# A change to a kernel

A Trainium2 kernel in Tile for eight cores. Each change is traced through the code before it is run; then its result is given, and at the end why.

## The inputs

From the reference program:

~~~python
kernel_name = 'mk_recurrent_d1_jaxref_r8_0c49fc'
~~~

The reference program's inputs, by name, type and shape, before any split over the cores:

~~~text
L0_attn_x: bfloat16 [2, 512, 512]
L0_attn_wq_a: bfloat16 [192, 512]
L0_attn_q_norm_w: bfloat16 [192]
L0_attn_wq_b: bfloat16 [6144, 192]
L0_attn_wkv_a: bfloat16 [128, 512]
L0_attn_kv_norm_w: bfloat16 [64]
L0_attn_wkv_b: bfloat16 [8192, 64]
L0_attn_wo: bfloat16 [512, 4096]
L0_ffn_W_base: bfloat16 [512, 512]
L0_ffn_b_base: bfloat16 [512]
L0_ffn_W_router: bfloat16 [8, 512]
L0_ffn_lora_A: bfloat16 [8, 16, 512]
L0_ffn_lora_B: bfloat16 [8, 512, 16]
~~~

## The kernel

This version passes the check below. Parts that the changes do not touch are left out, as marked.

~~~python
import random
import ml_dtypes
import numpy as np
from concourse import bass, mybir
from concourse.libnrt import (TRN2_NUM_CORES_PER_NODE, PhysicalAddress, get_dma_mask_from_physical,
                              logical_to_physical_core_id)
BF = mybir.dt.bfloat16
F32 = mybir.dt.float32
ALU = mybir.AluOpType
ACTF = mybir.ActivationFunctionType
AX = mybir.AxisListType
NEG = -1.0e30
SCALE = float(192.0 ** -0.5)
def input_shard_spec():
    g = ("core_b", "hbm")
    h = ("core_b", "hbm", "core_a")
    return {
        "L0_attn_x": ("core_a", g, None),
        "L0_attn_wq_b": (h, None),
        "L0_attn_wkv_b": (h, None),
        "L0_attn_wo": (None, h),
    }
def xfer(mask, dpa, sem, src, dst):
    return bass.RemoteDMATransfer(dma_engine_mask=mask, srcs=[src],
                                  dsts=[bass.Dst(dst, rid=dpa.rid, pnc=dpa.pnc, write_sem=sem)])
def consts():
    bf = ml_dtypes.bfloat16
    perm = np.zeros((128, 256), np.float32)
    for half, base in ((0, 0), (1, 64)):
        for c in range(64):
            src = 2 * c if c < 32 else 2 * (c - 32) + 1
            perm[base + src, half * 64 + c] = 1.0
            swc = (c + 32) % 64
            perm[base + src, 128 + half * 64 + swc] = 1.0
    s = np.arange(128)
    mask = np.where(s[None, :] <= s[:, None], 0.0, NEG).astype(np.float32)
# ... lines 37 to 39 left out
    cosT = np.tile(cos.T, (4, 1))
    sinT = np.tile(np.concatenate([-sin.T, sin.T], 0), (2, 1))
    rope_k = np.concatenate([cos, cos, -sin, sin], 1).reshape(512, 128).astype(bf)
    a = np.concatenate([perm, mask], 1).astype(bf)
    b = np.concatenate([cosT, sinT], 1).astype(bf)
    return a, b, rope_k
class Plan:
    HOP = {"PE": 0.20, "ACT": 0.16, "DVE": 0.16, "POOL": 0.12, "X": 0.0}
    GATED = ("PE", "ACT", "DVE")
    def __init__(self, free, slots):
        self.free, self.slots, self.tasks = dict(free), dict(slots), []
    def buf(self, tag):
        return {"tag": tag, "users": [], "tile": None, "held": False}
    def add(self, engines, rank, deps, fn, bufs=(), lag=0.0, hold=0.0, gate=False):
        t = {"eng": list(engines.items()), "rank": rank, "deps": [d for d in deps if d is not None], "fn": fn, "bufs": bufs, "lag": lag, "hold": hold,
             "n": len(self.tasks), "gate": gate, "end": None, "by": None}
        for b in bufs:
            b["users"].append(t)
        self.tasks.append(t)
        return t
    def at(self, time):
        return {"end": time, "by": "X", "lag": 0.0, "n": None}
    def prepare(self):
        tasks = self.tasks
        self.deps = [[d["n"] for d in t["deps"] if d["n"] is not None] for t in tasks]
        self.base = [max([d["end"] for d in t["deps"] if d["n"] is None], default=0.0) for t in tasks]
        self.succ = [[] for _ in tasks]
        for n, ds in enumerate(self.deps):
            for d in ds:
                self.succ[d].append(n)
        bufs = []
# ... lines 71 to 74 left out
        self.bufs = bufs
# ... lines 76 to 82 left out
    def schedule(self, prio):
# ... lines 84 to 89 left out
        end, by = [None] * len(tasks), [None] * len(tasks)
        wait = [len(d) for d in self.deps]
        todo = [n for n in range(len(tasks)) if not wait[n]]
        gate = 0.0
        order = []
        while todo:
            cand, first = [], 1e9
            for n in todo:
# ... lines 98 to 109 left out
                for e, dur in t["eng"]:
                    r = max(self.base[n], slot, free[e], gate if t["gate"] else 0.0)
                    for d in self.deps[n]:
                        r = max(r, end[d] + ((0.0 if e == "PE" else 0.13) if by[d] == e else hop[by[d]]) + tasks[d]["lag"] + t["hold"])
                    if best is None or r + dur < best[0] + best[1]:
# ... lines 115 to 117 left out
            if not cand:
                return None
            (start, dur, e), n = min((c for c in cand if c[0][0] <= first + 0.12), key=lambda c: prio[c[1]])
            t = tasks[n]
# ... lines 122 to 143 left out
        if len(order) < len(tasks):
            return None
        return max(end), order
    def run(self, tries):
        self.prepare()
        rng = random.Random(1)
        best = None
        for prio in ([t["rank"] for t in self.tasks], [-x for x in self.tail]):
            got = self.schedule(prio)
            print("PLANTRY", got and got[0])
            if got and (best is None or got[0] < best[0]):
                best = (got[0], got[1], prio)
        for k in range(tries):
            prio = list(best[2])
            scale = rng.choice((0.3, 1.0, 3.0))
            if rng.random() < 0.5:
                prio = [p + (rng.gauss(0, scale) if rng.random() < 0.1 else 0.0) for p in prio]
            else:
                at = rng.randrange(len(prio))
                for n in range(at, min(len(prio), at + rng.randrange(1, 12))):
                    prio[n] += rng.choice((-1, 1)) * scale
            got = self.schedule(prio)
            if got and got[0] <= best[0]:
                best = (got[0], got[1], prio)
        print("PLANBEST", best[0])
        for _, _, n, e in sorted(best[1], key=lambda o: o[:2]):
            self.tasks[n]["fn"](e)
def kernel(tc, ins, outs):
    nc = tc.nc
    NODE = TRN2_NUM_CORES_PER_NODE
    POOL = mybir.EngineType.Pool
# ... lines 175 to 179 left out
    out = outs[0]
    c_pm, c_rope, c_k = consts()
    pm_d = nc.inline_tensor(c_pm, name="pm_d")
    rope_d = nc.inline_tensor(c_rope, name="rope_d")
    ropek_d = nc.inline_tensor(c_k, name="ropek_d")
    with tc.sbuf_pool(name="sb", bufs=1) as sb, tc.sbuf_pool(name="wk", bufs=3) as wk, \
            tc.psum_pool(name="ps", bufs=2) as ps:
        T = lambda shape, dt, name: sb.tile(shape, dt, name=name)
        xs = T([128, 512], BF, "xs")
        wqa = T([96, 2, 512], BF, "wqa")
        wkva = T([128, 512], BF, "wkva")
        wla = T([128, 512], BF, "wla")
        wr = T([8, 512], BF, "wr")
        ropek = T([128, 128], BF, "ropek")
        kvw = T([128, 64], BF, "kvw")
        qnw_b = T([96, 2], BF, "qnw_b")
        pm = T([128, 384], BF, "pm")
        wkvs = T([128, 4, 2, 64], BF, "wkvs")
        wnope = T([128, 4, 192], BF, "wnope")
        wpe = T([128, 2, 192], BF, "wpe")
        rope = T([128, 1024], BF, "rope")
        won = T([128, 4, 512], BF, "won")
        wb = T([128, 4, 512], BF, "wb")
        lb = T([128, 4, 8, 16], BF, "lb")
        bB = T([128, 512], BF, "bB")
        nc.sync.dma_start(out=xs[:], in_=x[:, :])
        nc.sync.dma_start(out=wqa[:], in_=wq_a[:, :].rearrange("(k p) d -> p k d", p=96))
        nc.sync.dma_start(out=wkva[:], in_=wkv_a[:, :])
        pid = nc.sync.partition_id()
        tokblk = nc.sync.snap((pid % 4) * 128)
        nc.sync.dma_start(out=ropek[:], in_=ropek_d[bass.ds(tokblk, 128), :])
        nc.sync.dma_start(out=kvw[:], in_=kv_norm_w[:].partition_broadcast(128))
        nc.sync.dma_start(out=wla[:], in_=lora_A[:, :, :].rearrange("e r d -> (e r) d"))
        nc.sync.dma_start(out=wr[:], in_=W_router[:, :])
        nc.sync.dma_start(out=wkvs[:], in_=wkv_b[:, :].rearrange("(h d) c -> d h c", d=128).rearrange("d (h two) c -> d h two c", two=2))
        wqv = wq_b[:, :].rearrange("(h d) r -> d h r", d=192)
        nc.sync.dma_start(out=wnope[:], in_=wqv[0:128])
        nc.sync.dma_start(out=pm[:], in_=pm_d[:, :])
        nc.sync.dma_start(out=qnw_b[:], in_=q_norm_w[:].rearrange("(k p) -> p k", p=96))
        wqp = wq_b[:, :].rearrange("(p two d) r -> two d p r", two=2, d=192)
        nc.sync.dma_start(out=wpe[0:64], in_=wqp[0, 128:192])
        nc.sync.dma_start(out=wpe[64:128], in_=wqp[1, 128:192])
        nc.sync.dma_start(out=rope[:], in_=rope_d[:, :])
        def late_loads():
            nc.vector.memset(won[0:1, 0, 0:1], 0.0)
            nc.sync.dma_start(out=won[:], in_=wo[:, :].rearrange("(n p) v -> p n v", p=128))
        def ffn_loads():
            nc.scalar.copy(wb[0:1, 0, 0:1], ones[0:1, 0:1])
            nc.scalar.copy(lb[0:1, :, 0, 0:1], ones[0:1, 0:4].unsqueeze(2))
            nc.scalar.copy(bB[0:1, 0:1], ones[0:1, 0:1])
            nc.sync.dma_start(out=wb[:], in_=W_base[:, :].rearrange("(n p) d -> p n d", p=128))
            for n in range(4):
                nc.sync.dma_start(out=lb[:, n], in_=lora_B[:, n * 128:(n + 1) * 128, :].rearrange("e o r -> o e r"))
            nc.sync.dma_start(out=bB[:], in_=b_base[:].partition_broadcast(128))
        perm, mask = pm[:, 0:256], pm[:, 256:384]
        cosT, sinT = rope[:, 0:512], rope[:, 512:1024]
        wkn = lambda h: wkvs[:, h, 0, :]
        wv = lambda h: wkvs[:, h, 1, :]
        ones = T([128, 128], BF, "ones")
        ident = T([128, 128], BF, "ident")
        mhalf = T([128, 2], F32, "mhalf")
        tri = T([128, 128], BF, "tri")
        QTs = T([96, 2, 128], BF, "QTs")
        KCs = T([128, 194], BF, "KCs")
        wrm = T([128, 512], BF, "wrm")
        nc.vector.memset(wrm[:], 0.0)
        nc.vector.memset(KCs[:, 192:194], 1.0)
        with tc.manual_schedule(engines={POOL}):
            nc.gpsimd.memset(ones[:], 1.0)
            nc.gpsimd.affine_select(ident[:], ones[:], pattern=[[-1, 128]], base=0, channel_multiplier=1,
                                    compare_op=ALU.is_equal, fill=0.0)
            nc.gpsimd.memset(mhalf[:], -0.5)
            nc.gpsimd.affine_select(tri[:], ones[:], pattern=[[1, 128]], base=0, channel_multiplier=-1,
                                    compare_op=ALU.is_ge, fill=0.0)
        QTa = T([96, 4, 2, 128], BF, "QTa")
        KCa = T([128, 4, 194], BF, "KCa")
        gxr = T([128, 4, 2, 128], BF, "gxr")
        W1b = T([96, 2, 2, 384], BF, "W1b")
        wvob = T([128, 2, 512], BF, "wvob")
        rec = [T([128, 4, 128], BF, f"rec{i}") for i in range(4)]
        fin = [T([128, 2, 512], BF, f"fin{i}") for i in range(4)]
        with tc.manual_schedule(engines={POOL}):
            for i in range(4):
                nc.gpsimd.memset(fin[i][:], 0.0)
        def F(shape, dt):
            return ps.tile(shape, dt, name="F", tag="F", bufs=1)
        def S():
            return ps.tile([128, 512], F32, name="S", tag="S", bufs=4)
        sems_n = 13
        cc_cm = tc.collective(replica_groups=[list(range(8))],
                              shared_outs=[QTa[:], KCa[:], gxr[:], W1b[:], wvob[:]] + [r[:] for r in rec] + [f[:] for f in fin], sems=sems_n)
        with cc_cm as cc:
            sQ, sK, sG = cc.sems[0:3]
            srec, sfin = cc.sems[3:7], cc.sems[7:11]
            sW, sV = cc.sems[11:13]
            def arms():
                for arm in tc.SwitchCoreId([POOL], n=512):
                    me = arm.logical % 8
                    base = arm.logical - me
                    phys = lambda r: logical_to_physical_core_id((base + r) % NODE, arm.node_id_4, trn_type="TRN2")
                    yield arm, me, phys
            def to_group(sem, src, dst):
                for arm, me, phys in arms():
                    cc.remote_dma_fused([xfer(0xF << (4 * d), PhysicalAddress.from_phys(phys(me - me % 4 + d)), sem.sem,
                                              src(d), dst(me % 4)) for d in range(4)])
            def to_partner(sem, src, dst):
                for arm, me, phys in arms():
                    mate = phys((me + 4) % 8)
                    full = get_dma_mask_from_physical(phys(me), mate)
                    bits = [k for k in range(16) if (full >> k) & 1][:8]
                    assert len(bits) == 8
                    cc.remote_dma_fused([xfer(sum(1 << k for k in bits), PhysicalAddress.from_phys(mate), sem.sem, src, dst)])
            st = T([128, 6], F32, "st")
            mv = T([128, 2], F32, "mv")
            nmean = T([128, 1], F32, "nmean")
            ve = T([128, 1], F32, "ve")
            eps = T([128, 1], F32, "eps")
            rstd = T([128, 1], F32, "rstd")
            xc = T([128, 512], BF, "xc")
            xT = T([128, 4, 128], BF, "xT")
            xcT = T([128, 4, 128], BF, "xcT")
            wc = [T([128, 320], BF, f"wc{k}") for k in range(4)]
            wcl = T([128, 4, 136], BF, "wcl")
            jq = T([128, 192], BF, "jq")
            ss = T([128, 2], F32, "ss")
            kt = T([128, 64], BF, "kt")
            t1 = T([128, 2, 32], F32, "t1")
            t2 = T([128, 2, 32], F32, "t2")
            rr = T([128, 2], F32, "rr")
            qn = T([128, 192], BF, "qn")
            lh = T([128, 128], BF, "lh")
            qnw = T([96, 2], F32, "qnw")
            W1 = T([96, 2, 2, 384], BF, "W1")
            rows = [(wqa[:, 0, :], 0, 96), (wqa[:, 1, :], 96, 96), (wkva[:], 192, 128)]
            def absorb_k():
                pa = S()
                for k in range(2):
                    for h in range(4):
                        nc.tensor.matmul(pa[0:96, k * 256 + h * 64:k * 256 + h * 64 + 64], lhsT=wnope[:, h, k * 96:(k + 1) * 96],
                                         rhs=wkn(h), start=True, stop=True)
                return pa
            def absorb_pe(k):
                pb = ps.tile([128, 512], F32, name="O" if k else "PT", tag="PT" if k == 0 else "O", bufs=k + 1)
                for p in range(2):
                    nc.tensor.matmul(pb[0:96, p * 256:(p + 1) * 256], lhsT=wpe[:, p, k * 96:(k + 1) * 96], rhs=perm,
                                     start=True, stop=True)
                return pb
            def put_k(pa):
                for k in range(2):
                    nc.vector.tensor_scalar(W1[:, k, :, 0:128], pa[0:96, k * 256:k * 256 + 256].rearrange("p (a b) -> p a b", a=2),
                                            qnw[:, k:k + 1], None, op0=ALU.mult)
            def put_pe(k, pb):
                nc.scalar.mul(W1[:, k, :, 128:384], pb[0:96, :].rearrange("p (a b) -> p a b", a=2), qnw[:, k:k + 1])
            with tc.manual_schedule(engines={mybir.EngineType.PE, mybir.EngineType.Activation, mybir.EngineType.DVE, POOL}):
                pw_ = ps.tile([128, 256], F32, name="O", tag="O", bufs=2)
                for k in range(11):
                    nc.tensor.matmul(pw_[:], lhsT=wrm[:, 0:128], rhs=wrm[:, 0:256], start=True, stop=True)
                nc.vector.bn_stats(st[:], xs[:])
                nc.vector.bn_aggr(mv[:], st[:])
                nc.vector.tensor_scalar(xc[:], xs[:], mv[:, 0:1], None, op0=ALU.subtract)
                nc.vector.tensor_scalar(ve[:], mv[:, 1:2], 1e-5, None, op0=ALU.add)
                nc.gpsimd.tensor_tensor(rstd[:], ve[:], mhalf[:, 0:1], op=ALU.pow)
                nc.vector.tensor_scalar(nmean[:], mv[:, 0:1], -1.0, None, op0=ALU.mult)
                nc.vector.tensor_scalar(eps[:], ve[:], 1e-6, None, op0=ALU.mult)
                def fill(n, cols=256):
                    for _ in range(n):
                        nc.tensor.matmul(pw_[:, 0:cols], lhsT=wrm[:, 0:128], rhs=wrm[:, 0:cols], start=True, stop=True)
                pts = [ps.tile([128, 320], BF, name="S", tag="S", bufs=4) for k in range(4)]
                for group in (rows[0:2], rows[2:3]):
                    for k in range(4):
                        for src, c0, n in group:
                            nc.tensor.transpose(pts[k][:, c0:c0 + n], src[:, k * 128:(k + 1) * 128], ident[0:n, 0:n])
                px = F([128, 4, 128], BF)
                for k in range(4):
                    nc.tensor.transpose(px[:, k, :], xc[:, k * 128:(k + 1) * 128], ident[:])
# ... lines 355 to 366 left out
                ptl = ps.tile([128, 4, 136], BF, name="PT", tag="PT", bufs=1)
# ... lines 368 to 403 left out
                fill(4)
                for arm, me, phys in arms():
                    trs = []
                    for d in range(4):
                        dpa = PhysicalAddress.from_phys(phys(me - me % 4 + d))
                        trs.append(xfer(0x3 << (4 * d), dpa, sQ.sem, QTs[:].rearrange("p a b -> p (a b)"),
                                        QTa[:, me % 4].rearrange("p a b -> p (a b)")))
                        trs.append(xfer(0xC << (4 * d), dpa, sK.sem, KCs[:], KCa[:, me % 4]))
                    cc.remote_dma_fused(trs)
                g = Plan(free={"PE": 10.3, "ACT": 10.3, "DVE": 9.5, "POOL": 9.5},
                         slots={"S": [10.2] * 4, "PT": [10.2] * 1, "O": [10.2], "F": [10.2]})
                PEC = 0.000513
                def ptile(b, shape, dt):
                    b["tile"] = ps.tile(shape, dt, name=b["tag"], tag=b["tag"], bufs={"S": 4, "PT": 1, "O": 2, "F": 1}[b["tag"]])
                    return b["tile"]
                def engine(e):
                    return {"DVE": nc.vector, "POOL": nc.gpsimd}[e]
                def copy(e, out, in_):
                    nc.scalar.copy(out, in_) if e == "ACT" else engine(e).tensor_copy(out, in_)
                xQ, xK = g.at(11.65), g.at(11.65)
                cc.wait_inc(sQ, 8, acquire=[QTa[:]])
                cc.wait_inc(sK, 8, acquire=[KCa[:]])
                t_k = g.add({"DVE": 0.78}, -100, [], lambda e: put_k(pa))
                bpb = {"tag": "O", "users": [], "tile": None, "held": True}
                t_pe = g.add({"ACT": 1.1}, -99, [], lambda e: (put_pe(1, pb1), ffn_loads()), bufs=[bpb])
                t_w = g.add({"POOL": 1.0}, -98, [t_k, t_pe],
                            lambda e: (to_partner(sW, W1[:].rearrange("p a b c -> p (a b c)"), W1b[:].rearrange("p a b c -> p (a b c)")),
                                       cc.wait_inc(sW, 8, acquire=[W1b[:]])), lag=1.8)
                wvo = T([128, 2, 512], BF, "wvo")
                wots = [T([128, 2, 512], BF, f"wot{p}") for p in range(2)]
                tv = []
                for p in range(2):
                    bt, bw = g.buf("PT"), g.buf("F")
                    def wo_t(e, p=p, bt=bt):
                        pt = ptile(bt, [128, 2, 512], BF)
                        for q in range(2):
                            for n in range(4):
                                h = 2 * p + q
                                nc.tensor.transpose(pt[:, q, n * 128:(n + 1) * 128], won[:, n, h * 128:(h + 1) * 128], ident[:])
                    def wo_m(e, p=p, bw=bw):
                        pw = ptile(bw, [128, 512], F32)
                        for q in range(2):
                            nc.tensor.matmul(pw[q * 64:(q + 1) * 64, :], lhsT=wv(2 * p + q), rhs=wots[p][:, q, :], start=True, stop=True)
                    a = g.add({"PE": 0.53}, 1.15 + p, [g.at(13.2)], wo_t, bufs=[bt])
                    b = g.add({"DVE": 0.6, "ACT": 0.904}, 1.16 + p, [a], lambda e, p=p, bt=bt: copy(e, wots[p][:], bt["tile"][:]), bufs=[bt])
                    c = g.add({"PE": 0.75}, 2.5 + p, [b], wo_m, bufs=[bw])
                    tv.append(g.add({"DVE": 0.6, "ACT": 0.478}, 2.6 + p, [c], lambda e, p=p, bw=bw: copy(e, wvo[:, p, :], bw["tile"][:]), bufs=[bw]))
                t_v = g.add({"POOL": 1.0}, 5, tv + [t_w],
                            lambda e: (to_partner(sV, wvo[:].rearrange("p a b -> p (a b)"), wvob[:].rearrange("p a b -> p (a b)")),
                                       cc.wait_inc(sV, 8, acquire=[wvob[:]])), lag=1.8)
                qT = [T([128, 2, 512], BF, f"qT{p}") for p in range(4)]
                q_ready = {}
                def query(p, rank, src):
                    parts = {}
                    for o in (1, 2, 0):
                        b = g.buf("S")
                        def mm(e, o=o, b=b):
                            dst = ptile(b, [128, 512], F32)
                            for k in range(2):
                                nc.tensor.matmul(dst[:].rearrange("p (a b) -> p a b", a=4),
                                                 lhsT=(W1 if p < 2 else W1b)[:, k, p % 2, o * 128:(o + 1) * 128],
                                                 rhs=QTa[:, :, k, :], start=(k == 0), stop=(k == 1))
                        parts[o] = (g.add({"PE": 1024 * PEC}, rank + 0.01 * (o or 3), src, mm, bufs=[b]), b)
                    ty = T([128, 512], BF, f"ty{p}")
                    tz = T([128, 512], BF, f"tz{p}")
                    def rot(e, dst, b, tab):
                        nc.vector.tensor_tensor(dst[:], b["tile"][:], tab, op=ALU.mult)
                    ry = g.add({"DVE": 0.602}, rank + 0.1, [parts[1][0]], lambda e: rot(e, ty, parts[1][1], cosT), bufs=[parts[1][1]])
                    rz = g.add({"DVE": 0.602}, rank + 0.11, [parts[2][0]], lambda e: rot(e, tz, parts[2][1], sinT), bufs=[parts[2][1]])
                    bx = parts[0][1]
                    for q in range(2):
                        lo, hi = q * 64, q * 64 + 64
                        cx = g.add({"ACT": 0.478, "DVE": 0.6}, rank + 0.2 + 0.01 * q, [parts[0][0]],
                                   lambda e, q=q, lo=lo, hi=hi: copy(e, qT[p][0:64, q, :], bx["tile"][lo:hi, :]), bufs=[bx])
                        ad = g.add({"DVE": 0.335}, rank + 0.2 + 0.01 * q, [ry, rz],
                                   lambda e, q=q, lo=lo, hi=hi: engine(e).tensor_tensor(qT[p][64:128, q, :], ty[lo:hi, :], tz[lo:hi, :], op=ALU.add))
                        q_ready[2 * p + q] = [cx, ad]
                part = [T([128, 512], BF, f"part{i}") for i in range(4)]
                sec = T([128, 4, 128], BF, "sec")
                gx = T([128, 4, 2, 128], BF, "gx")
                pv_done, pos = {}, {}
                state = {"rank": 0.0}
                def unit(i, heads):
                    r = state["rank"]
                    state["rank"] += 1.0
                    nb, n = i + 1, len(heads)
                    nk = nb * 128
                    bs, bt = g.buf("S"), g.buf("PT")
                    nm = T([128, n], F32, f"nm{i}_{heads[0]}")
                    P = wk.tile([128, n, nk], BF, name="P", bufs=5)
                    PT = wk.tile([128, n, nb, 128], BF, name="PTs", bufs=4)
                    def f_s(e):
                        s = ptile(bs, [128, 512], F32)
                        for a, h in enumerate(heads):
                            o = a * nk
                            nc.tensor.matmul(s[:, o:o + nk].rearrange("p (a b) -> p a b", a=nb), lhsT=qT[h // 2][:, h % 2, i * 128:(i + 1) * 128],
                                             rhs=KCa[:, 0:nb, 0:128], start=True, stop=False)
                            nc.tensor.matmul(s[:, o + i * 128:o + nk], lhsT=ident[:], rhs=mask, start=False, stop=True)
                    def f_max(e):
                        nc.vector.tensor_reduce(nm[:], bs["tile"][:, 0:n * nk].rearrange("p (a b) -> p a b", a=n), axis=AX.X, op=ALU.max, negate=True)
                    def f_exp(e):
                        for a in range(n):
                            nc.scalar.activation(P[:, a, :], bs["tile"][:, a * nk:(a + 1) * nk], ACTF.Exp, bias=nm[:, a:a + 1], scale=1.0)
                    def f_t(e):
                        pt = ptile(bt, [128, n, nb, 128], BF)
                        for a in range(n):
                            for t in range(nb):
                                nc.tensor.transpose(pt[:, a, t, :], P[:, a, t * 128:(t + 1) * 128], ident[:])
                    def f_pv(e):
                        for a, h in enumerate(heads):
                            if pos[i, h // 4]["tile"] is None:
                                ptile(pos[i, h // 4], [128, 4, 65], F32)
                            O = pos[i, h // 4]["tile"]
                            for t in range(nb):
                                nc.tensor.matmul(O[:, h % 4, :], lhsT=PT[:, a, t, :], rhs=KCa[:, t, 128:193], start=(t == 0), stop=(t == i))
                    need = sum((q_ready[h] for h in heads), []) + [xK]
                    a1 = g.add({"PE": n * (nk + 128) * PEC}, r + 0.5, need, f_s, bufs=[bs])
                    a2 = g.add({"DVE": n * nk / 960 + 0.07}, r + 0.4, [a1], f_max, bufs=[bs])
                    a3 = g.add({"ACT": n * (nk * 0.000833 + 0.146)}, r + 0.3, [a2], f_exp, bufs=[bs])
                    a4 = g.add({"PE": n * nk * PEC}, r + 0.2, [a3], f_t, bufs=[bt])
                    a5 = g.add({"DVE": n * nk * 0.00052 + 0.07, "ACT": n * nk * 0.000833 + 0.055}, r + 0.1, [a4],
                               lambda e: copy(e, PT[:], bt["tile"][:]), bufs=[bt])
                    grp = heads[0] // 4
# ... lines 527 to 529 left out
                    pv_done.setdefault((i, grp), []).append(a6)
                    return r
                def unit_t(i, heads):
                    r = state["rank"]
                    state["rank"] += 1.0
                    nb, n = i + 1, len(heads)
                    per = 4 // n
                    PT = wk.tile([128, nb, n, 128], BF, name=f"PX{n}", bufs=4)
                    need = sum((q_ready[h] for h in heads), []) + [xK]
                    done = []
                    for t0 in range(0, nb, per):
                        ts = list(range(t0, min(nb, t0 + per)))
                        bs = g.buf("S")
                        def f_s(e, ts=ts, bs=bs):
                            s = ptile(bs, [128, 512], F32)
                            for a, t in enumerate(ts):
                                for c in range(0, n, 2):
                                    o = (a * n + c) * 128
                                    dst = s[:, o:o + 256].rearrange("p (a b) -> p a b", a=2)
                                    nc.tensor.matmul(dst, lhsT=KCa[:, t, 0:128], rhs=qT[heads[c] // 2][:, :, i * 128:(i + 1) * 128],
                                                     start=True, stop=True)
                        def f_exp(e, ts=ts, bs=bs):
                            m = len(ts) * n * 128
                            nc.scalar.activation(PT[:, ts[0]:ts[-1] + 1].rearrange("p a b c -> p (a b c)"), bs["tile"][:, 0:m], ACTF.Exp)
# ... lines 554 to 556 left out
                    def f_cut(e):
                        if e == "DVE":
                            nc.vector.tensor_tensor(PT[:, i], PT[:, i], tri[:].unsqueeze(1).to_broadcast([128, n, 128]), op=ALU.mult)
                        else:
                            nc.gpsimd.affine_select(PT[:, i], PT[:, i], pattern=[[0, n], [1, 128]], base=0, channel_multiplier=-1,
                                                    compare_op=ALU.is_ge, fill=0.0)
                    done.append(g.add({"DVE": n * 128 * 0.00052 + 0.07, "POOL": n * 128 * 0.00186}, r + 0.2, [done[-1]], f_cut))
                    def f_pv(e):
                        for a, h in enumerate(heads):
                            if pos[i, h // 4]["tile"] is None:
                                ptile(pos[i, h // 4], [128, 4, 65], F32)
                            O = pos[i, h // 4]["tile"]
                            for t in range(nb):
                                nc.tensor.matmul(O[:, h % 4, :], lhsT=PT[:, t, a, :], rhs=KCa[:, t, 128:193], start=(t == 0), stop=(t == i))
# ... lines 571 to 574 left out
                    pv_done.setdefault((i, grp), []).append(a6)
                    return r
                RI = T([128, 4, 2, 4], F32, "RI")
                normed, parted = {}, {}
# ... lines 579 to 583 left out
                foT = T([128, 4, 128], BF, "fb_oT")
                def check(blocks, r):
                    lo, n = min(blocks), 8 * len(blocks)
                    cl = T([128, n], F32, f"cl{lo}")
                    goodb = T([128, 1], BF, f"goodb{lo}")
                    flag = T([1, 1], mybir.dt.int32, f"flag{lo}")
                    b, bf_ = g.buf("S"), g.buf("F")
                    def test(e):
                        ri = RI[:, lo:lo + len(blocks)].rearrange("p a b c -> p (a b c)")
                        nc.vector.tensor_scalar(cl[:], ri, 1e-30, 1e30, op0=ALU.max, op1=ALU.min)
                        nc.vector.scalar_tensor_tensor(cl[:], cl[:], 1.0, ri, op0=ALU.mult, op1=ALU.is_equal, accum_out=goodb[:])
                    a = g.add({"DVE": 0.45}, r, sum((normed[i] for i in blocks), []), test)
                    a = g.add({"PE": 0.1}, r, [a], lambda e: nc.tensor.matmul(ptile(b, [128, 512], F32)[0:1, 0:1], lhsT=goodb[:], rhs=ones[:, 0:1],
                                                                          start=True, stop=True), bufs=[b])
                    a = g.add({"DVE": 0.1}, r, [a], lambda e: nc.vector.tensor_copy(flag[:], b["tile"][0:1, 0:1]), bufs=[b])
                    return g.add({"PE": 0.1}, r, [a] + [parted[i] for i in blocks] + [t_v], lambda e: fallback(blocks, flag), bufs=[bf_], hold=0.5, gate=True)
                def fallback(blocks, flag):
                    v = nc.values_load(flag[0:1, 0:1], engines=[mybir.EngineType.PE, mybir.EngineType.Activation, mybir.EngineType.DVE])
                    f = lambda shape, dt: ps.tile(shape, dt, name="F", tag="F", bufs=1)
                    with tc.If(v < 128 * 8 * len(blocks)):
                        for i in blocks:
                            nb = i + 1
                            nk = nb * 128
# ... lines 607 to 630 left out
                def finish_block(i, r):
                    oT = T([128, 4, 128], BF, f"oT{i}")
                    es = []
                    for grp in range(2):
# ... lines 635 to 637 left out
                        def norm(e, bo=bo, ri=ri, on=on):
                            nc.vector.reciprocal(ri, bo["tile"][:, :, 64])
                            nc.vector.tensor_tensor(on[:], bo["tile"][:, :, 0:64], ri.unsqueeze(2).to_broadcast([128, 4, 64]), op=ALU.mult)
                        def tr(e, on=on, bf_=bf_):
                            po = ptile(bf_, [128, 2, 128], BF)
                            for a in range(2):
                                nc.tensor.transpose(po[:, a, :], on[:, 2 * a:2 * a + 2, :].rearrange("p a b -> p (a b)"), ident[:])
                        rr_ = r[grp] - 0.5
                        n1 = g.add({"DVE": 0.55}, rr_, pv_done[i, grp], norm, bufs=[bo])
                        normed.setdefault(i, []).append(n1)
                        n2 = g.add({"PE": 0.132}, rr_, [n1], tr, bufs=[bf_])
                        es.append(g.add({"ACT": 0.264, "DVE": 0.198}, rr_, [n2],
                                        lambda e, grp=grp, bf_=bf_: copy(e, oT[:, 2 * grp:2 * grp + 2, :], bf_["tile"][:]), bufs=[bf_]))
                    bp = g.buf("S")
                    def proj(e):
                        pp = ptile(bp, [128, 512], F32)
                        for a in range(4):
                            nc.tensor.matmul(pp[:], lhsT=oT[:, a, :], rhs=(wvo if a < 2 else wvob)[:, a % 2, :], start=(a == 0), stop=(a == 3))
                    p1 = g.add({"PE": 4 * 512 * PEC}, r[1], es + [t_v], proj, bufs=[bp])
                    p2 = g.add({"ACT": 0.478, "DVE": 0.6}, r[1], [p1], lambda e: copy(e, part[i][:], bp["tile"][:]), bufs=[bp])
                    parted[i] = p2
                    def send(e):
                        to_group(srec[i], lambda d: part[i][:, d * 128:(d + 1) * 128], lambda m: rec[i][:, m, :])
                        cc.wait_inc(srec[i], 16, acquire=[rec[i][:]])
                    return lambda dep: g.add({"POOL": 1.0}, r[1], [p2, dep], send, lag=1.2)
                def ffn(rt, r):
                    wbt = T([128, 4, 512], BF, "wbt")
                    lbt = T([128, 512], BF, "lbt")
                    late = g.at(18.0)
                    ev = []
                    for k in range(5):
                        b = g.buf("PT")
                        def tr(e, k=k, b=b):
                            pt = ptile(b, [128, 512], BF)
                            for n in range(4):
                                src = wb[:, n, k * 128:(k + 1) * 128] if k < 4 else lb[:, n].rearrange("o e r -> o (e r)")
                                nc.tensor.transpose(pt[:, n * 128:(n + 1) * 128], src, ident[:])
                        def evac(e, k=k, b=b):
                            if k < 4:
                                copy(e, wbt[:, k, :], b["tile"][:])
                            else:
                                nc.scalar.mul(lbt[:], b["tile"][:], 2.0)
                        a = g.add({"PE": 512 * PEC}, r + 0.1 * k, [late], tr, bufs=[b])
                        ev.append(g.add({"ACT": 0.478, "DVE": 0.335} if k < 4 else {"ACT": 0.478}, r + 0.1 * k, [a], evac, bufs=[b]))
                    bx, bl = g.buf("PT"), g.buf("PT")
                    lg = T([128, 8], F32, "lg")
                    cs8 = T([128, 8], F32, "cs8")
                    mx = T([128, 8], F32, "mx")
                    ng = T([128, 1], F32, "ng")
                    ex = T([128, 8], F32, "ex")
                    me = T([128, 8], F32, "me")
                    dn = T([128, 1], F32, "dn")
                    rd = T([128, 1], F32, "rd")
                    hw = T([128, 128], BF, "hw")
                    hwT = T([128, 128], BF, "hwT")
                    def xtr(e):
                        px = ptile(bx, [128, 4, 128], BF)
                        for k in range(4):
                            nc.tensor.transpose(px[:, k, :], xs[:, k * 128:(k + 1) * 128], ident[:])
                    def logits(e):
                        pl = ptile(bl, [128, 2, 8], F32)
                        for k in range(4):
                            nc.tensor.matmul(pl[:, 0, :], lhsT=ones[:], rhs=wcl[:, k, 128:136], start=(k == 0), stop=(k == 3))
                        for k in range(4):
                            nc.tensor.matmul(pl[:, 1, :], lhsT=xT[:, k, :], rhs=wcl[:, k, 128:136], start=(k == 0), stop=(k == 3))
                    def top(e):
                        pl = bl["tile"]
                        nc.vector.tensor_copy(cs8[:], pl[:, 0, :])
                        nc.vector.scalar_tensor_tensor(lg[:], cs8[:], nmean[:], pl[:, 1, :], op0=ALU.mult, op1=ALU.add)
                        nc.vector.max(mx[:], lg[:])
                        nc.vector.tensor_scalar(ng[:], mx[:, 0:1], rstd[:], -1.0, op0=ALU.mult, op1=ALU.mult)
                    def gate(e):
                        nc.vector.scalar_tensor_tensor(me[:], lg[:], mx[:, 1:2], ex[:], op0=ALU.is_ge, op1=ALU.mult, accum_out=dn[:])
                        nc.vector.reciprocal(rd[:], dn[:])
                        nc.vector.scalar_tensor_tensor(hw[:].rearrange("p (e r) -> p e r", e=8), lh[:].rearrange("p (e r) -> p e r", e=8), rd[:],
                                                       me[:].unsqueeze(2).to_broadcast([128, 8, 16]), op0=ALU.mult, op1=ALU.mult)
                    a = g.add({"PE": 0.27}, rt, [], xtr, bufs=[bx])
                    a = g.add({"ACT": 0.478, "DVE": 0.335}, rt, [a], lambda e: copy(e, xT[:], bx["tile"][:]), bufs=[bx])
                    a = g.add({"PE": 0.3}, rt, [a], logits, bufs=[bl])
                    a = g.add({"DVE": 0.6}, rt, [a], top, bufs=[bl])
                    a = g.add({"ACT": 0.29}, rt, [a], lambda e: nc.scalar.activation(ex[:], lg[:], ACTF.Exp, bias=ng[:], scale=rstd[:]))
                    a = g.add({"DVE": 0.7}, rt, [a], gate)
                    bh = g.buf("PT")
                    a = g.add({"PE": 0.07}, rt, [a], lambda e: nc.tensor.transpose(ptile(bh, [128, 128], BF)[:], hw[:], ident[:]), bufs=[bh])
                    hwt = g.add({"ACT": 0.16, "DVE": 0.132}, rt, [a], lambda e: copy(e, hwT[:], bh["tile"][:]), bufs=[bh])
                    bg = g.buf("PT")
                    z = T([128, 512], F32, "z")
                    th = T([128, 512], F32, "th")
                    def base(e):
                        pg = ptile(bg, [128, 512], F32)
                        for k in range(4):
                            nc.tensor.matmul(pg[:], lhsT=xcT[:, k, :], rhs=wbt[:, k, :], start=(k == 0), stop=False)
                        nc.tensor.matmul(pg[:], lhsT=hwT[:], rhs=lbt[:], start=False, stop=True)
                    def out_g(e):
                        nc.vector.scalar_tensor_tensor(gx[:, :, 0, :], th[:].rearrange("p (d c) -> p d c", d=4), 1.0,
                                                       z[:].rearrange("p (d c) -> p d c", d=4), op0=ALU.add, op1=ALU.mult)
                    a = g.add({"PE": 5 * 512 * PEC}, r + 1, ev + [hwt], base, bufs=[bg])
                    a = g.add({"DVE": 0.6}, r + 1, [a], lambda e: nc.vector.scalar_tensor_tensor(z[:], bg["tile"][:], rstd[:], bB[:], op0=ALU.mult, op1=ALU.add), bufs=[bg])
                    a = g.add({"ACT": 0.52}, r + 1, [a], lambda e: nc.scalar.activation(th[:], z[:], ACTF.Tanh, scale=0.5))
                    a = g.add({"DVE": 0.6}, r + 1, [a], out_g)
                    c = g.add({"POOL": 0.55}, r, [], lambda e: nc.gpsimd.tensor_copy(gx[:, :, 1, :], xs[:].rearrange("p (d c) -> p d c", d=4)))
                    def send(e):
                        to_group(sG, lambda d: gx[:, d].rearrange("p a b -> p (a b)"), lambda m: gxr[:, m].rearrange("p a b -> p (a b)"))
                        cc.wait_inc(sG, 16, acquire=[gxr[:]])
                    return g.add({"POOL": 1.0}, r + 1, [a, c], send, lag=1.2)
                def to_rank0(i, blocks):
                    for arm, me, phys in arms():
                        full = get_dma_mask_from_physical(phys(me), phys(0))
                        bits = [k for k in range(16) if (full >> k) & 1][-4:]
                        cc.remote_dma_fused([xfer(sum(1 << k for k in bits), PhysicalAddress.from_phys(phys(0)), sfin[i].sem,
                                                  sec[:, i, :], fin[i][:, me // 4, me % 4 * 128:me % 4 * 128 + 128])])
                        if me == 0:
                            for b in blocks:
                                cc.wait_inc(sfin[b], 32, acquire=[fin[b][:]])
                def combine(i, r, deps, after=None, blocks=()):
                    tb = T([128, 128], F32, f"tb{i}")
                    b = g.buf("S")
                    def total(e):
                        t = ptile(b, [128, 512], F32)
                        for m in range(4):
                            nc.tensor.matmul(t[:, 0:128], lhsT=ident[:], rhs=rec[i][:, m, :], start=(m == 0), stop=(m == 3))
                    def f(e):
                        nc.vector.scalar_tensor_tensor(tb[:], b["tile"][:, 0:128], 0.5, gxr[:, i, 0, :], op0=ALU.mult, op1=ALU.mult)
                        nc.vector.tensor_tensor(sec[:, i, :], tb[:], gxr[:, i, 1, :], op=ALU.add)
                    a = g.add({"PE": 512 * PEC}, r, deps, total, bufs=[b])
                    a = g.add({"DVE": 0.54}, r, [a], f, bufs=[b])
                    return g.add({"POOL": 1.5}, r, [a, after], lambda e: to_rank0(i, blocks))
                query(0, 0.0, [t_k, t_pe, xQ])
                query(1, 1.0, [t_k, t_pe, xQ])
                rs = []
                for p in range(4):
                    if p in (1, 2):
                        query(1 + p, state["rank"] + 0.9, [t_w])
                    rs.append(unit_t(3, [2 * p, 2 * p + 1]))
                t_g = ffn(1.12, rs[1] + 0.95)
                send3 = finish_block(3, [rs[1] + 1, rs[3] + 1])
                rs3 = rs
                rs = [unit_t(2, list(range(4 * k, 4 * k + 4))) for k in range(2)]
                ok3 = check([3], rs3[3] + 1)
                s3 = send3(ok3)
                send2 = finish_block(2, [rs[0] + 1, rs[1] + 1])
                rs0 = [unit(0, list(range(4 * k, 4 * k + 4))) for k in range(2)]
                ok2 = check([2], rs[1] + 1)
                send0 = finish_block(0, [rs0[0] + 1, rs0[1] + 1])
                rs = [unit_t(1, list(range(4 * k, 4 * k + 4))) for k in range(2)]
                send1 = finish_block(1, [rs[0] + 1, rs[1] + 1])
                s2 = send2(ok2)
                ok1 = check([1], rs[1] + 0.4)
                s0, s1 = send0(None), send1(ok1)
                combine(3, state["rank"], [s3, t_g])
                combine(2, state["rank"] + 0.1, [s2, t_g])
                combine(0, state["rank"] + 2.0, [s0, t_g], after=s1)
                combine(1, state["rank"] + 3.0, [s1, t_g], blocks=[3, 2, 0, 1])
                g.run(2000)
        ov = out[:, :, :].rearrange("b (i p) c -> p i b c", p=128)
        with tc.If(pid == 0):
            for i in (3, 2, 0, 1):
                nc.sync.dma_start(out=ov[:, i], in_=fin[i][:])
~~~

## The check

Each version is built for the chip and then run in the instruction-level simulator with its race detector on. The run must end, and the outputs must be finite and agree with the reference within bounds. A version can fail by a data race, a semaphore race, a deadlock, NaN or inf, wrong values, a read of memory that it has not written, or a refusal by the build. The simulator fills memory that was never written with NaN and refuses most reads of bytes that still belong to an earlier tile. Tile gives a tile its slot at its first write; tiles of one tag take their slots in the order in which the code first writes them, while other ready work may be reordered; a deadlock over slots is found when the kernel is built.

## Change 1, to the kernel above

~~~diff
--- before.py
+++ after.py
@@ -257,21 +257,21 @@
         W1b = T([96, 2, 2, 384], BF, "W1b")
         wvob = T([128, 2, 512], BF, "wvob")
         rec = [T([128, 4, 128], BF, f"rec{i}") for i in range(4)]
-        fin = [T([128, 2, 512], BF, f"fin{i}") for i in range(4)]
+        fin = [T([128, 2, 2, 512], BF, f"fin{i}") for i in range(2)]
         with tc.manual_schedule(engines={POOL}):
-            for i in range(4):
+            for i in range(2):
                 nc.gpsimd.memset(fin[i][:], 0.0)
         def F(shape, dt):
             return ps.tile(shape, dt, name="F", tag="F", bufs=1)
         def S():
             return ps.tile([128, 512], F32, name="S", tag="S", bufs=4)
-        sems_n = 13
+        sems_n = 11
         cc_cm = tc.collective(replica_groups=[list(range(8))],
                               shared_outs=[QTa[:], KCa[:], gxr[:], W1b[:], wvob[:]] + [r[:] for r in rec] + [f[:] for f in fin], sems=sems_n)
         with cc_cm as cc:
             sQ, sK, sG = cc.sems[0:3]
-            srec, sfin = cc.sems[3:7], cc.sems[7:11]
-            sW, sV = cc.sems[11:13]
+            srec, sfin = cc.sems[3:7], cc.sems[7:9]
+            sW, sV = cc.sems[9:11]
             def arms():
                 for arm in tc.SwitchCoreId([POOL], n=512):
                     me = arm.logical % 8
@@ -740,16 +740,17 @@
                         to_group(sG, lambda d: gx[:, d].rearrange("p a b -> p (a b)"), lambda m: gxr[:, m].rearrange("p a b -> p (a b)"))
                         cc.wait_inc(sG, 16, acquire=[gxr[:]])
                     return g.add({"POOL": 1.0}, r + 1, [a, c], send, lag=1.2)
-                def to_rank0(i, blocks):
+                def to_rank0(half):
                     for arm, me, phys in arms():
                         full = get_dma_mask_from_physical(phys(me), phys(0))
-                        bits = [k for k in range(16) if (full >> k) & 1][-4:]
-                        cc.remote_dma_fused([xfer(sum(1 << k for k in bits), PhysicalAddress.from_phys(phys(0)), sfin[i].sem,
-                                                  sec[:, i, :], fin[i][:, me // 4, me % 4 * 128:me % 4 * 128 + 128])])
-                        if me == 0:
-                            for b in blocks:
-                                cc.wait_inc(sfin[b], 32, acquire=[fin[b][:]])
-                def combine(i, r, deps, after=None, blocks=()):
+                        bits = [k for k in range(16) if (full >> k) & 1][-8:]
+                        cc.remote_dma_fused([xfer(sum(1 << k for k in bits), PhysicalAddress.from_phys(phys(0)), sfin[half].sem,
+                                                  sec[:, 2 * half:2 * half + 2, :],
+                                                  fin[half][:, :, me // 4, me % 4 * 128:me % 4 * 128 + 128])])
+                        if me == 0 and half == 0:
+                            cc.wait_inc(sfin[1], 64, acquire=[fin[1][:]])
+                            cc.wait_inc(sfin[0], 64, acquire=[fin[0][:]])
+                def combine(i, r, deps):
                     tb = T([128, 128], F32, f"tb{i}")
                     b = g.buf("S")
                     def total(e):
@@ -760,8 +761,7 @@
                         nc.vector.scalar_tensor_tensor(tb[:], b["tile"][:, 0:128], 0.5, gxr[:, i, 0, :], op0=ALU.mult, op1=ALU.mult)
                         nc.vector.tensor_tensor(sec[:, i, :], tb[:], gxr[:, i, 1, :], op=ALU.add)
                     a = g.add({"PE": 512 * PEC}, r, deps, total, bufs=[b])
-                    a = g.add({"DVE": 0.54}, r, [a], f, bufs=[b])
-                    return g.add({"POOL": 1.5}, r, [a, after], lambda e: to_rank0(i, blocks))
+                    return g.add({"DVE": 0.54}, r, [a], f)
                 query(0, 0.0, [t_k, t_pe, xQ])
                 query(1, 1.0, [t_k, t_pe, xQ])
                 rs = []
@@ -784,12 +784,15 @@
                 s2 = send2(ok2)
                 ok1 = check([1], rs[1] + 0.4)
                 s0, s1 = send0(None), send1(ok1)
-                combine(3, state["rank"], [s3, t_g])
-                combine(2, state["rank"] + 0.1, [s2, t_g])
-                combine(0, state["rank"] + 2.0, [s0, t_g], after=s1)
-                combine(1, state["rank"] + 3.0, [s1, t_g], blocks=[3, 2, 0, 1])
+                c3 = combine(3, state["rank"], [s3, t_g])
+                c2 = combine(2, state["rank"] + 0.1, [s2, t_g])
+                r1 = g.add({"POOL": 1.3}, state["rank"] + 1.0, [c3, c2], lambda e: to_rank0(1))
+                c0 = combine(0, state["rank"] + 2.0, [s0, t_g])
+                c1 = combine(1, state["rank"] + 3.0, [s1, t_g])
+                g.add({"POOL": 1.3}, state["rank"] + 4.0, [c0, c1, r1], lambda e: to_rank0(0))
                 g.run(2000)
         ov = out[:, :, :].rearrange("b (i p) c -> p i b c", p=128)
         with tc.If(pid == 0):
-            for i in (3, 2, 0, 1):
-                nc.sync.dma_start(out=ov[:, i], in_=fin[i][:])
+            for half in (1, 0):
+                for i in range(2):
+                    nc.sync.dma_start(out=ov[:, 2 * half + i], in_=fin[half][:, i])
~~~

### Trace

1. Hunks, in order.
   - `fin` goes from four [128,2,512] tiles to two [128,2,2,512] tiles, and its memset loop shrinks to 2.
   - `sems_n` goes from 13 to 11: `sfin = cc.sems[7:9]`, `sW, sV = cc.sems[9:11]`.
   - `to_rank0(half)` sends two blocks of `sec` in one transfer on up to 8 engines. Rank 0 waits for 64 on `sfin[1]`, then on `sfin[0]`.
   - `combine` loses `after`, `blocks` and its Pool task. Its DVE task loses `bufs=[b]` (tag S).
   - Two Pool tasks are added, `r1` for half 1 and a last one for half 0.
   - The output loop reads `fin[half][:, i]`.

2. Space and names. Old `fin` takes 4 × 2 × 512 × 2 = 8192 bytes per partition. The new one takes 2 × 2 × 2 × 512 × 2 = 8192, so nothing grows. `shared_outs` iterates `fin` and picks up both tiles. The range(2) memset covers each tile whole, so no byte of `fin` lacks a first write.

3. Semaphore slices. 0:3 are sQ, sK, sG; 3:7 are srec; 7:9 are sfin; 9:11 are sW and sV. That makes 11 with no overlap. `sfin` is indexed only with `half` in {0,1}, and no use of `sfin[b]` remains.

4. Transfer shapes. For half 1, `sec[:, 2:4, :]` is [128,2,128], 512 contiguous bytes per partition. On core 5, `fin[1][:, :, 1, 128:256]` is [128,2,128] with a middle step of 2 × 512 = 1024 elements. Shapes agree and partitions come from dim 0 alone. The middle step stays inside the row of 2048 elements: the last element is 1024 + 512 + 255 = 1791. For core 7 it is 1024 + 512 + 511 = 2047, the row's last. Eight cores times two blocks fill all of `fin[half]` exactly once, so no two senders share a byte.

5. Is a three-dimensional operand legal here? The other transfers flatten theirs to two dimensions, as in `QTs[:].rearrange("p a b -> p (a b)")`. The new destination cannot be flattened, because its two runs are 2048 bytes apart. The Trainium skill's DMA page restricts SBUF-side patterns whose later dims step whole partitions or run past the tensor's row; neither occurs. It gives no limit of two dimensions, and 256-byte runs are only slower. The printed code does not close this against a builder check, so it remains a residual risk.

6. Does the count reach 64? The passing code waits for 32 with 4 engines from 8 cores, and `to_partner` waits for 8 with 8 engines from one core, so one engine counts one. New: 8 engines × 8 cores = 64 per half. `bits[-8:]` yields 8 only if `full` has at least 8 bits for each pair (me, 0). The assert in `to_partner` proves that only for pairs four apart, including 4→0. The pairs 0→0, 1→0, 2→0 and so on were proved only up to 4 by the old `[-4:]`. If a mask were shorter, rank 0 would never reach 64. Nothing printed shows a short mask; `to_group` uses its own masks, which together span all 16 engines. This stays an unproved point, not a found fault.

7. Could a wait be met by the wrong increments? Each `sfin[half]` receives exactly 64 increments and has one wait for 64. The half 0 send cannot feed `sfin[1]`. A partial sum from other cores cannot total 64, so each wait means all eight transfers have landed.

8. Order on Pool. `r1` has deps [c3, c2] and the last task has [c0, c1, r1]. `run` emits the tasks sorted by planned time, so every engine's order follows the deps. Rank 0's waits sit after its own second send and come last in that chain. All cores share one order. Rank 0's own sends all come before these waits, so the waits close no cycle between cores. The old `after=s1` is replaced by c1, which follows s1.

9. Who writes `sec` before each send? c3 and c2 write `sec[:, 3]` and `sec[:, 2]`; `r1` reads exactly 2:4. c0 and c1 write 0:2, read by the last send. If c0 runs while the half 1 transfer is still reading, it touches disjoint columns. Tile tracks the accesses in any case.

10. The dropped `bufs=[b]`. In `combine`, `total` (PE) creates the S tile, and `f` (DVE) reads `b["tile"]`. The planner now lists only PE as a user of b, so it may count that slot free at the end of `total`. Can another matmul overwrite the bank before `f`? Tile's release of a tile depends on all its accessors, `f` included, and the real slot count is `bufs=4`. A new S writer would wait on PE for `f`; there is no overwrite and no PSUM conflict.

11. Can that wait become a deadlock? It needs four other S tiles still live, a further S write placed on PE before `f`, and on DVE, ahead of `f`, an instruction needing that PE write or a later one. Take `total(3)`: `f(3)` becomes ready about 0.2 µs after it ends. The planner takes only candidates starting within 0.12 µs of the earliest, so lower-ranked work delays `f(3)` only while DVE stays full. Late S users are few: `proj` for 2, 0 and 1, the one-column check tiles for 2 and 1, some unit scores, and the other totals. For `total(1)`, the last, only the preceding totals compete: at most four combine tiles in all, exactly the four slots. A cycle would therefore need a crowded DVE while `total(3)` or `total(2)` is out. The combine ranks are the highest, so their totals tend to run when the rest is drained. The search's random changes and the partly left out `schedule` and `prepare` keep this from being excluded; printed lines do not show it occurring.

12. Output. `ov[:, 2*half+i]` is [128, 2, 512] in p, b, c; `fin[half][:, i]` is [128, 2, 512] with b in dim 1. The sender wrote `me // 4` into b and block `2*half + i` at index i, which matches. For half 1, i = 0 gives block 2; the old order 3, 2, 0, 1 changes only the issue sequence. The reads follow the acquire of both `fin` tiles on rank 0, the only core inside `If(pid == 0)`.

13. Weighing. Values, indices, semaphore totals and space agree. Open points are the planner's lost S user (possible deadlock, needs an unfavourable schedule), masks shorter than 8 (a hang) and a builder check on three-dimensional remote operands. None follows from the printed lines. The riskiest new access is the eight-way strided write into `fin[half]`, closed by `cc.wait_inc(sfin[1], 64, acquire=[fin[1][:]])` and its twin for half 0. The forecast is a pass, with deadlock as the main alternative.

Verdict before the run: it passes the check (chance of passing: 70 in 100).

### Result

The version was refused by the build.

~~~text
AssertionError: expected contiguous dims after the partition dim: ap=[[2048, 128], [1024, 2], [1, 128]]
~~~

## Trying a fix

Step 5 left this open as a builder check: [2048, 128] is the partition dim of `fin[half]`, [1024, 2] its strided block dim, [1, 128] the columns. The repair must make each sender's two blocks adjacent per partition, 256 elements at index `me`, and reorder on output.

~~~diff
--- before.py
+++ after.py
@@ -258,5 +258,5 @@
         wvob = T([128, 2, 512], BF, "wvob")
         rec = [T([128, 4, 128], BF, f"rec{i}") for i in range(4)]
-        fin = [T([128, 2, 2, 512], BF, f"fin{i}") for i in range(2)]
+        fin = [T([128, 8, 256], BF, f"fin{i}") for i in range(2)]
         with tc.manual_schedule(engines={POOL}):
             for i in range(2):
@@ -746,6 +746,6 @@
                         bits = [k for k in range(16) if (full >> k) & 1][-8:]
                         cc.remote_dma_fused([xfer(sum(1 << k for k in bits), PhysicalAddress.from_phys(phys(0)), sfin[half].sem,
-                                                  sec[:, 2 * half:2 * half + 2, :],
-                                                  fin[half][:, :, me // 4, me % 4 * 128:me % 4 * 128 + 128])])
+                                                  sec[:, 2 * half:2 * half + 2, :].rearrange("p a b -> p (a b)"),
+                                                  fin[half][:, me])])
                         if me == 0 and half == 0:
                             cc.wait_inc(sfin[1], 64, acquire=[fin[1][:]])
@@ -796,3 +796,5 @@
             for half in (1, 0):
                 for i in range(2):
-                    nc.sync.dma_start(out=ov[:, 2 * half + i], in_=fin[half][:, i])
+                    for b in range(2):
+                        nc.sync.dma_start(out=ov[:, 2 * half + i, b].rearrange("p (m c) -> p m c", c=128),
+                                          in_=fin[half][:, 4 * b:4 * b + 4, i * 128:(i + 1) * 128])
~~~

Source and destination become [128, 256], contiguous per partition. Each `fin` tile still holds 2048 elements; eight senders fill it once. Output reads four senders of batch `b`, block `i`, as [128, 4, 128] on both sides. Semaphore totals stay 64. The new strided output DMAs are a small risk; short masks under `[-8:]` and the planner's lost S user may have been hidden. A pass is likelier than not. Chance of passing: 77 in 100.

The patched version passed the check.

The pass confirms that one run of 256 per sender is accepted and that waits of 64 and the output agree. The patch cures the fault and keeps the merged send. It gives up four output DMAs for eight, with 128-column runs; no hunk was tested alone, and nothing ran on a chip. "The repair must make each sender's two blocks adjacent" is too strong: the kernel before the change sent each block as its own run.

## Why change 1 failed

The build's rule comes from the message: an SBUF operand of `cc.remote_dma_fused`, as used here, must be contiguous after the partition dim. Indexing `me // 4` and taking 128 columns leaves a gap of 1024 − 128 = 896 elements between the destination's two runs; the source `sec[:, 2 * half:2 * half + 2, :]` is one run of 256. Before the change, each transfer carried one block, so `fin[i][:, me // 4, ...]` was a single run of 128.

On a chip. The build refuses this version, so no program exists and nothing reaches a chip.

The trace in hindsight. Step 5 reached the right operand and then let it go. It wrote that the destination "cannot be flattened", weighed only the addressing rules of a skill page, and added that 256-byte runs "are only slower", so a builder check became a "residual risk". The printed code pointed the other way: `QTs`, `W1`, `wvo`, `gx` and `gxr` are all flattened by `rearrange` for sending, and every other remote operand, such as `rec[i][:, m, :]`, is one run per partition. The new destination was the only one with a gap. Step 4 computed the 1024-element step without comparing it with the 128 elements, the length of one run, that the step would need to be for the two runs to adjoin.

Step 13 names the strided write into `fin[half]` as the riskiest access and calls it closed by `cc.wait_inc`; a declared count orders later accesses to `fin` and does nothing for the shape of the operand. Step 8 also treats `cc.wait_inc` as something placed after rank 0's send in Pool's order; by default it executes nothing itself and makes rank 0's later accesses to `fin` wait. Step 11 overcounts when it asks for four other live S tiles: of the four slots the combine's own tile holds one, so three others suffice. The code behind the suspicions of steps 6, 10 and 11 (`[-8:]`, the dropped `bufs=[b]`) stands unchanged in the patched version, whose run met neither a short mask nor a deadlock.

To carry over. When a change merges remote transfers or otherwise reshapes a remote operand, write out the [step, count] pairs of both operands and check that the dims after the partition dim form one contiguous run. An operand that cannot be flattened, where the kernel's other remote operands are all single runs, is the place to expect this builder's refusal.
